# A change to a kernel

A Trainium2 kernel in raw Bass. Each change is traced through the code before it is run; then its result is given, and at the end why.

## The inputs

From the reference program:

~~~python
kernel_name = 'mk_macaron_d1_jaxref_r8_5d2a1e'
~~~

The reference program's inputs, by name, type and shape:

~~~text
L0_attn_x: float32 [1, 1024, 256]
L0_attn_Wq: float32 [256, 2048]
L0_attn_Wk: float32 [256, 2048]
L0_attn_Wv: float32 [256, 2048]
L0_attn_Wproj: float32 [2048, 256]
L0_attn_q_rms_w: float32 [128]
L0_attn_k_rms_w: float32 [128]
L0_attn_subln_w: float32 [128]
L0_ffn_gate_w: float32 [8, 256]
L0_ffn_gate_b: float32 [8]
L0_ffn_w1: bfloat16 [8, 176, 256]
L0_ffn_w2: bfloat16 [8, 256, 176]
L0_ffn_w3: bfloat16 [8, 176, 256]
L0_ffn_sw1: bfloat16 [176, 256]
L0_ffn_sw2: bfloat16 [256, 176]
L0_ffn_sw3: bfloat16 [176, 256]
~~~

## The kernel

This version passes the check below.

~~~python
from contextlib import ExitStack
import numpy as np
import concourse.bass as bass
from concourse import mybir
F32 = mybir.dt.float32
F32R = mybir.dt.float32r
BF16 = mybir.dt.bfloat16
ALU = mybir.AluOpType
ACT = mybir.ActivationFunctionType
AX_X = mybir.AxisListType.X
P = 128
EPS = 1e-5
MASKED = 1e30
LN_FLOOR = 60
BANK = 512
def need(engine, semaphore, count):
    if not isinstance(count, int) or count > 0:
        engine.wait_ge(semaphore, count)
def macaron_kernel(nc, x_in, w_qkv, w_proj, q_w, k_w, y_w, gate_w, gate_b, w_up_a, w_up_b, w_down, out):
    T, C = x_in.shape
    H = w_qkv.shape[0]
    D = P
    E = gate_w.shape[1]
    J = w_down.shape[0]
    INTER = J // (E + 1)
    TB = T // P
    CC = C // P
    JT = -(-J // P)
    JPAD = JT * P
    JTAIL = J - (JT - 1) * P
    HB = TB // 2
    HT = T // 2
    assert (T, C, D) == (1024, 256, 128) and HT == BANK
    SLOPE = [2.0 ** (-8.0 / H * (h + 1)) for h in range(2)]
    SLOPE_STEP = 2.0 ** (-8.0 / H * 2)
    QSCALE = -float(D) ** -0.5
    CHUNKS = [[(c, min(4, t + 1 - c)) for c in range(0, t + 1, 4)] for t in range(TB)]
    FIRST = [sum(len(CHUNKS[u]) for u in range(t)) for t in range(TB)]
    NCH = sum(len(c) for c in CHUNKS)
    with ExitStack() as ctx:
        def sb(name, shape, dt=F32):
            return ctx.enter_context(nc.sbuf_tensor(name, shape, dt))
        def sem(name):
            return ctx.enter_context(nc.semaphore(name))
        x = sb("x", [P, TB, C])
        xT_hi = sb("xT_hi", [P, CC, T], F32R)
        xT_lo = sb("xT_lo", [P, CC, T], F32R)
        ident = sb("ident", [P, P])
        ROW_AT = [18, 12, 15, 8, 0, 15, 8, 0]
        srow = sb("srow", [P, 21 * P])
        xn = srow[:, 0:TB * C].rearrange("p (b c) -> p b c", c=C)
        stage_a = srow[:, 0:TB * C].bitcast(BF16)[:, 0:CC * J].rearrange("p (c j) -> p c j", c=CC)
        PAIR_AT = [8, 0, 8, 0]
        pT_hi = sb("pT_hi", [P, 14, 2 * P], F32R)
        pT_lo = sb("pT_lo", [P, 14, 2 * P], F32R)
        qkv = sb("qkv", [P, TB, 3 * D])
        sq = sb("sq", [P, HB, 2 * D])
        qT_hi = sb("qT_hi", [P, 2, T], F32R)
        qT_lo = sb("qT_lo", [P, 2, T], F32R)
        kT = sb("kT", [P, 2, 2, T], F32R)
        kT_hi, kT_lo = kT[:, 0, :, :], kT[:, 1, :, :]
        v_hi = sb("v_hi", [P, 2, TB, D], F32R)
        v_lo = sb("v_lo", [P, 2, TB, D], F32R)
        raw = sb("raw", [P, 2 * (CC * 3 * D + C)])
        wraw = raw[:, 0:2 * CC * 3 * D].rearrange("p (a c d) -> p a c d", a=2, c=CC)
        wpraw = raw[:, 2 * CC * 3 * D:].rearrange("p (a c) -> p a c", a=2)
        stage_d = raw[:, :].bitcast(BF16)[:, 0:JT * C].rearrange("p (t c) -> p t c", t=JT)
        w_hi = sb("w_hi", [P, CC, 3 * D], F32R)
        w_lo = sb("w_lo", [P, CC, 3 * D], F32R)
        wp_hi = sb("wp_hi", [P, C], F32R)
        wp_lo = sb("wp_lo", [P, C], F32R)
        alibi = sb("alibi", [P, 2, T])
        stage_b = alibi[:, :, :].rearrange("p a t -> p (a t)").bitcast(BF16)[:, 0:CC * J].rearrange(
            "p (c j) -> p c j", c=CC)
        yT_hi = sb("yT_hi", [P, T], F32R)
        yT_lo = sb("yT_lo", [P, T], F32R)
        ysq = sb("ysq", [P, T])
        up_a = sb("up_a", [P, CC, JPAD], F32R)
        up_b = sb("up_b", [P, CC, JPAD], F32R)
        down = kT[:, :, :, :].rearrange("p a b t -> p (a b t)")[:, 0:JT * C].rearrange("p (t c) -> p t c", t=JT)
        expert_of = sb("expert_of", [P, JPAD], F32R)
        cwT = qT_hi[:, 0, :]
        gt, eq = (ysq[:, k * TB * E * E:(k + 1) * TB * E * E].rearrange("p (b f) -> p b f", f=E) for k in range(2))
        flat = qkv[:, :, :].rearrange("p b d -> p (b d)")
        ff_s = flat[:, 0:2 * BANK].rearrange("p (r t) -> p r t", r=2)
        ff_m = flat[:, 2 * BANK:4 * BANK].rearrange("p (r t) -> p r t", r=2)
        ff_h = flat[:, 4 * BANK:6 * BANK].rearrange("p (r t) -> p r t", r=2)
        HRING = 3
        hT_hi, hT_lo = (t[:, 0:2 * HRING, :].rearrange("p a t -> p (a t)").rearrange("p (r t) -> p r t", t=BANK)
                        for t in (pT_hi, pT_lo))
        cw_rows = sq[:, :, :].rearrange("p a (r e) -> p (a r) e", e=P)
        expert_f = ysq
        bn = sb("bn", [P, TB, 6])
        mv = sb("mv", [P, TB, 2])
        lnv = sb("lnv", [P, TB])
        rstd = sb("rstd", [P, TB])
        qk_ss = sb("qk_ss", [P, 2, HB * 2])
        qk_ln = sb("qk_ln", [P, 2, HB * 2])
        qk_r = sb("qk_r", [P, 2, HB * 2])
        y_e = sb("y_e", [P, TB])
        y_t = sb("y_t", [P, TB])
        y_ln = sb("y_ln", [P, TB])
        y_f = sb("y_f", [P, TB])
        ones = sb("ones", [P, 1])
        neg_max = sb("neg_max", [P, 2, TB])
        row_sum = sb("row_sum", [P, 2, TB])
        q_w_sb = sb("q_w_sb", [P, 1])
        q_scale = sb("q_scale", [P, 1])
        k_scale = sb("k_scale", [P, 1])
        y_scale = sb("y_scale", [P, 1])
        epst = sb("epst", [P, 1])
        slope_step = sb("slope_step", [P, 1])
        carrier = sb("carrier", [P, 1])
        gw = sb("gw", [P, CC, E])
        gw2 = sb("gw2", [P, CC, 2 * E], F32R)
        gb = sb("gb", [P, TB * E])
        lower = sb("lower", [P, E, E])
        R = {n: sb("r_" + n, [P, TB * E]) for n in
             ("z", "a", "u", "w", "lw", "d", "i", "rd", "v", "sp", "L", "mn", "s", "b")}
        R |= {"rank": R["d"], "cw": R["w"]}
        ps = ctx.enter_context(nc.psum_tensor("ps", [P, 8, BANK], F32))
        PT_BANK, M_BANK = 2, 4
        Y_BANK = (7, 6)
        X_BANK = (6, 7)
        A_BANK, B_BANK, G_BANK, ACC_BANK = 0, 2, 4, 6
        scores = ps[:, 0:2, :].rearrange("p a t -> p (a t)")
        y_sums = ps[:, X_BANK[0], 0:TB]
        s_x = [sem(f"s_x{i}") for i in range(2)]
        s_small = sem("s_small")
        s_in_a, s_in_b, s_in_d = sem("s_in_a"), sem("s_in_b"), sem("s_in_d")
        s_w = [sem(f"s_w{i}") for i in range(2)]
        s_wp = [sem(f"s_wp{i}") for i in range(2)]
        s_expert = sem("s_expert")
        s_out = sem("s_out")
        s_zeroed, s_const = sem("s_zeroed"), sem("s_const")
        s_cwzero, s_cwone = sem("s_cwzero"), sem("s_cwone")
        s_escratch, s_eof, s_dist, s_cast_d = sem("s_escratch"), sem("s_eof"), sem("s_dist"), sem("s_cast_d")
        s_alibi = sem("s_alibi")
        s_sq, s_qkn = sem("s_sq"), sem("s_qkn")
        s_wlo, s_wplo = sem("s_wlo"), sem("s_wplo")
        s_cast_a = sem("s_cast_a")
        s_lnv, s_rstd, s_xThi = sem("s_lnv"), sem("s_rstd"), sem("s_xThi")
        s_rt_act, s_cwhi = sem("s_rt_act"), sem("s_cwhi")
        s_silu, s_hhi = sem("s_silu"), sem("s_hhi")
        s_exp, s_pthi, s_row = sem("s_exp"), sem("s_pthi"), sem("s_row")
        s_qkln, s_qkr, s_xhi, s_vhi = sem("s_qkln"), sem("s_qkr"), sem("s_xhi"), sem("s_vhi")
        s_yhi, s_ysq, s_yln, s_yf = sem("s_yhi"), sem("s_ysq"), sem("s_yln"), sem("s_yf")
        s_whi, s_wphi = sem("s_whi"), sem("s_wphi")
        s_cast_b, s_gw, s_qs = sem("s_cast_b"), sem("s_gw"), sem("s_qs")
        s_bn, s_mv, s_xn, s_xTlo = sem("s_bn"), sem("s_mv"), sem("s_xn"), sem("s_xTlo")
        s_rt_dve, s_cwT = sem("s_rt_dve"), sem("s_cwT")
        s_m, s_h, s_hlo, s_acc = sem("s_m"), sem("s_h"), sem("s_hlo"), sem("s_acc")
        s_ttr, s_ptlo, s_qkss, s_xlo = sem("s_ttr"), sem("s_ptlo"), sem("s_qkss"), sem("s_xlo")
        s_ylo, s_ye, s_yt, s_vlo, s_pjadd = sem("s_ylo"), sem("s_ye"), sem("s_yt"), sem("s_vlo"), sem("s_pjadd")
        s_xtr, s_logit, s_cwtr = sem("s_xtr"), sem("s_logit"), sem("s_cwtr")
        s_a, s_b, s_g, s_down = sem("s_a"), sem("s_b"), sem("s_g"), sem("s_down")
        s_scored, s_pt, s_pv, s_qkv = sem("s_scored"), sem("s_pt"), sem("s_pv"), sem("s_qkv")
        s_xt, s_pj, s_yss = sem("s_xt"), sem("s_pj"), sem("s_yss")
        RT_DVE, RT_ACT = 22, 5
        block = ctx.enter_context(nc.Block())
        KB, QB, KA, QA = range(4)
        def xuse(i, pos):
            return 2 + 4 * i + pos
        def pair_part(pT, t, b0, nb):
            at = PAIR_AT[t // 2] + b0
            return pT[:, at:at + nb, (t % 2) * P:(t % 2 + 1) * P]
        def chunk_bank(t, c, nb):
            return ps[:, PT_BANK + (FIRST[t] + c) % 2, 0:nb * P].rearrange("p (b k) -> p b k", k=P)
        def half_columns(half):
            return slice(half * HT, (half + 1) * HT)
        def run_heads(engine, body):
            for i in (-1, 0, 1):
                body(i, i // 2, i % 2)
            with engine.Fori(1, H // 2 - 1) as it:
                body(2 * it, it, 0)
                body(2 * it + 1, it, 1)
            for i in (H - 2, H - 1, H):
                body(i, i // 2, i % 2)
        def parts(i):
            if not isinstance(i, int):
                return True, True, True, True
            return 0 <= i < H, i + 1 < H, i >= 1, i + 2 < H
        @block.sync
        def _(sp):
            def load_down():
                sp.dma_start(stage_d[:, 0:JT - 1, :],
                             w_down[0:(JT - 1) * P, :].rearrange("(t p) c -> p t c", p=P)).then_inc(s_in_d, 16)
            def load_down_tail():
                sp.dma_start(stage_d[0:JTAIL, JT - 1, :], w_down[(JT - 1) * P:, :]).then_inc(s_in_d, 16)
            sp.dma_start(x[:, 0:HB, :], x_in[0:HT, :].rearrange("(b p) c -> p b c", p=P)).then_inc(s_x[0], 16)
            sp.dma_start(x[:, HB:, :], x_in[HT:, :].rearrange("(b p) c -> p b c", p=P)).then_inc(s_x[1], 16)
            for dst, src in ((gw[:, :, :], gate_w.rearrange("(c p) e -> p c e", p=P)), (gb[:, :], gate_b),
                             (q_w_sb[:, :], q_w), (k_scale[:, :], k_w), (y_scale[:, :], y_w)):
                sp.dma_start(dst, src).then_inc(s_small, 16)
            sp.dma_start(stage_b, w_up_b.rearrange("(c p) j -> p c j", p=P)).then_inc(s_in_b, 16)
            load_down()
            sp.wait_ge(s_zeroed, 3)
            load_down_tail()
            sp.wait_ge(s_xtr, 4)
            sp.dma_start(stage_a, w_up_a.rearrange("(c p) j -> p c j", p=P)).then_inc(s_in_a, 16)
            sp.wait_ge(s_eof, 2)
            sp.dma_start(expert_of[32:32 + E + 1, :].bitcast(F32), expert_of[0:E + 1, :].bitcast(F32)).then_inc(s_expert, 16)
            def load_w(n, slot):
                need(sp, s_wlo, n - 1)
                sp.dma_start(wraw[:, slot, :, :], w_qkv[n, :, :, :]).then_inc(s_w[slot], 16)
            def load_wp(n, slot):
                need(sp, s_wplo, n - 1)
                sp.dma_start(wpraw[:, slot, :], w_proj[n, :, :]).then_inc(s_wp[slot], 16)
            sp.wait_ge(s_cast_d, 1)
            for n in range(2):
                load_w(n, n)
                load_wp(n, n)
            for n in (2, 3):
                load_w(n, n % 2)
            with sp.Fori(2, H // 2) as it:
                for slot in range(2):
                    load_w(2 * it + slot, slot)
                    load_wp(2 * it + slot - 2, slot)
            for n in (H - 2, H - 1):
                load_wp(n, n % 2)
            sp.wait_ge(s_zeroed, 4)
            load_down()
            load_down_tail()
            for half in range(2):
                sp.wait_ge(s_acc, 2 * 3 + 2 * half)
                sp.dma_start(out[half * HT:(half + 1) * HT, :].rearrange("(b p) c -> p b c", p=P),
                             x[:, half * HB:(half + 1) * HB, :]).then_inc(s_out, 16)
            sp.wait_ge(s_out, 32)
        @block.gpsimd
        def _(pool):
            pool.memset(ident[:, :], 0.0).then_inc(s_zeroed, 1)
            pool.wait_ge(s_zeroed, 1)
            pool.affine_select(out=ident[:, :], in_=ident[:, :], compare_op=ALU.not_equal, fill=1.0, base=0,
                               pattern=[[-1, P]], channel_multiplier=1).then_inc(s_const, 1)
            pool.memset(epst[:, :], EPS).then_inc(s_const, 1)
            pool.memset(slope_step[:, :], SLOPE_STEP)
            pool.memset(ones[:, :], 1.0)
            pool.memset(lower[:, :, :], 1.0).then_inc(s_zeroed, 1)
            pool.wait_ge(s_zeroed, 2)
            pool.affine_select(out=lower[:, :, :], in_=lower[:, :, :], compare_op=ALU.is_gt, fill=0.0, base=0,
                               pattern=[[1, E], [-1, E]], channel_multiplier=0).then_inc(s_const, 1)
            pool.memset(up_a[:, :, J:JPAD].bitcast(F32), 0.0)
            pool.memset(up_b[:, :, J:JPAD].bitcast(F32), 0.0)
            pool.memset(stage_d[:, JT - 1, :], 0.0).then_inc(s_zeroed, 1)
            def clear_combine_rows(f):
                need(pool, s_qkss, 2 * H * f)
                pool.memset(cw_rows[:, :, :], 0.0).then_inc(s_cwzero, 1)
                pool.wait_ge(s_cwzero, f + 1)
                for r in (0, 32):
                    last = pool.memset(cw_rows[:, :, r + E:r + E + 1], 1.0)
                last.then_inc(s_cwone, 1)
            clear_combine_rows(0)
            for n, lo in enumerate(range(0, JPAD, T)):
                k = min(T, JPAD - lo)
                need(pool, s_eof, n)
                pool.memset(expert_f[:, 0:k], 1.0).then_inc(s_escratch, 1)
                pool.wait_ge(s_escratch, 2 * n + 1)
                pool.affine_select(out=expert_f[:, 0:k], in_=expert_f[:, 0:k], compare_op=ALU.is_ge, fill=0.0,
                                   base=lo, pattern=[[1, k]], channel_multiplier=-INTER).then_inc(s_escratch, 1)
                pool.wait_ge(s_escratch, 2 * n + 2)
                pool.affine_select(out=expert_of[:, lo:lo + k], in_=expert_f[:, 0:k], compare_op=ALU.is_ge, fill=0.0,
                                   base=INTER - 1 - lo, pattern=[[-1, k]], channel_multiplier=INTER).then_inc(s_eof, 1)
            pool.wait_ge(s_in_d, 32)
            pool.tensor_copy(down[:, :, :], stage_d[:, :, :]).then_inc(s_cast_d, 1)
            pool.wait_ge(s_cast_b, 1)
            dist = alibi[:, 1, :]
            pool.iota(dist, pattern=[[-1, T]], base=T - P, channel_multiplier=1,
                      allow_small_or_imprecise_dtypes=True).then_inc(s_dist, 1)
            pool.wait_ge(s_dist, 1)
            pool.affine_select(out=dist, in_=dist, compare_op=ALU.is_ge, fill=MASKED, base=T - P,
                               pattern=[[-1, T]], channel_multiplier=1).then_inc(s_dist, 1)
            pool.wait_ge(s_dist, 2)
            pool.tensor_scalar(alibi[:, 0, :], dist, SLOPE[0], None, ALU.mult).then_inc(s_alibi, 1)
            pool.tensor_scalar(dist, dist, SLOPE[1], None, ALU.mult).then_inc(s_alibi, 1)
            def split_w(n, slot):
                pool.wait_ge(s_whi, n + 1)
                pool.tensor_tensor(w_lo[:, :, :], wraw[:, slot, :, :], w_hi[:, :, :].bitcast(F32), ALU.subtract)\
                    .then_inc(s_wlo, 1)
            def square_qk(n, half):
                pool.wait_ge(s_row, TB * n + HB * (half + 1))
                need(pool, s_qkss, 2 * n + half)
                qk = qkv[:, half * HB:(half + 1) * HB, 0:2 * D]
                pool.tensor_tensor(sq[:, :, :], qk, qk, ALU.mult).then_inc(s_sq, 1)
            def scale_qk(n, half):
                pool.wait_ge(s_qkr, 2 * n + half + 1)
                qk = qkv[:, half * HB:(half + 1) * HB, 0:2 * D].rearrange("p b (a d) -> p b a d", a=2)
                r = qk_r[:, half, :].rearrange("p (b a) -> p b a", a=2).unsqueeze(3).to_broadcast([P, HB, 2, D])
                pool.tensor_tensor(qk, qk, r, ALU.mult).then_inc(s_qkn, 1)
            split_w(0, 0)
            step_t = slope_step[:, :]
            def body(i, it, par):
                att, nxt, prev, after = parts(i)
                n = i + 1
                if prev and nxt:
                    pool.wait_ge(s_ttr, TB * i)
                    pool.tensor_tensor(alibi[:, 1 - par, :], alibi[:, 1 - par, :], step_t.to_broadcast([P, T]), ALU.mult)\
                        .then_inc(s_alibi, 1)
                if nxt:
                    square_qk(n, 0)
                if prev:
                    pool.wait_ge(s_wphi, i)
                    pool.tensor_tensor(wp_lo[:, :], wpraw[:, 1 - par, :], wp_hi[:, :].bitcast(F32), ALU.subtract)\
                        .then_inc(s_wplo, 1)
                if nxt:
                    scale_qk(n, 0)
                    square_qk(n, 1)
                    scale_qk(n, 1)
                if after:
                    split_w(i + 2, par)
            run_heads(pool, body)
            pool.wait_ge(s_wlo, H)
            pool.wait_ge(s_wplo, H)
            pool.memset(stage_d[:, JT - 1, :], 0.0).then_inc(s_zeroed, 1)
            clear_combine_rows(1)
            pool.wait_ge(s_scored, TB * H)
            pool.wait_ge(s_in_d, 64)
            pool.tensor_copy(down[:, :, :], stage_d[:, :, :]).then_inc(s_cast_d, 1)
        @block.scalar
        def _(act):
            def layer_norm(k):
                act.wait_ge(s_mv, k + 1)
                act.activation(lnv[:, :], mv[:, :, 1], ACT.Ln, bias=epst[:, :]).then_inc(s_lnv, 1)
                act.wait_ge(s_lnv, k + 1)
                act.activation(rstd[:, :], lnv[:, :], ACT.Exp, scale=-0.5).then_inc(s_rstd, 1)
                for half in range(2):
                    for c in range(CC):
                        act.wait_ge(s_xtr, 4 * k + 2 * half + c + 1)
                        act.activation(xT_hi[:, c, half * HT:(half + 1) * HT], ps[:, 2 * half + c, :], ACT.Copy)\
                            .then_inc(s_xThi, 1)
            def ffn(f):
                base = RT_DVE * f
                for n, (name, src, func, scale, after_dve) in enumerate((
                        ("a", "z", ACT.Abs, 1.0, 2), ("u", "a", ACT.Exp, -1.0, 2), ("lw", "w", ACT.Ln, 1.0, 3),
                        ("L", "sp", ACT.Ln, 1.0, 12), ("s", "L", ACT.Exp, 0.5, 14))):
                    act.wait_ge(s_rt_dve, base + after_dve)
                    if n == 1:
                        act.wait_ge(s_rt_act, RT_ACT * f + 1)
                    act.activation(R[name][:, :], R[src][:, :], func, scale=scale).then_inc(s_rt_act, 1)
                act.preload_act_table_set("silu_and_others")
                act.wait_ge(s_cwtr, f + 1)
                act.activation(cwT[:, :], ps[:, G_BANK:G_BANK + 2, :].rearrange("p a t -> p (a t)"), ACT.Copy)\
                    .then_inc(s_cwhi, 1)
                def hi(g):
                    act.wait_ge(s_h, g + 1)
                    need(act, s_down, g - HRING + 1)
                    act.activation(hT_hi[:, g % HRING, :], ff_h[:, g % 2, :], ACT.Copy).then_inc(s_hhi, 1)
                for u in range(2 * JT):
                    g = 2 * JT * f + u
                    act.wait_ge(s_a, g + 1)
                    need(act, s_m, g - 1)
                    act.activation(ff_s[:, g % 2, :], ps[:, A_BANK + g % 2, :], ACT.Silu).then_inc(s_silu, 1)
                    if u:
                        hi(g - 1)
                hi(2 * JT * (f + 1) - 1)
            act.preload_act_table_set("natural_log_exp_and_others")
            layer_norm(0)
            act.wait_ge(s_in_a, 16)
            act.activation(up_a[:, :, 0:J], stage_a, ACT.Copy).then_inc(s_cast_a, 1)
            ffn(0)
            act.preload_act_table_set("natural_log_exp_and_others")
            layer_norm(1)
            def split_w(n, slot, use):
                act.wait_ge(s_w[slot], 16 * (use + 1))
                need(act, s_qkv, TB * n)
                act.activation(w_hi[:, :, :], wraw[:, slot, :, :], ACT.Copy).then_inc(s_whi, 1)
            def exp(i, par, t):
                act.wait_ge(s_ttr, TB * i + t + 1)
                row = srow[:, P * ROW_AT[t]:P * (ROW_AT[t] + t + 1)]
                act.activation(row, row, ACT.Exp, bias=neg_max[:, par, t:t + 1], scale=-1.0,
                               accum_out=row_sum[:, par, t:t + 1]).then_inc(s_exp, 1)
            def qkv_row(n, tb):
                act.wait_ge(s_qkv, TB * n + tb + 1)
                if tb == 0:
                    need(act, s_vlo, n)
                act.activation(qkv[:, tb, :], ps[:, M_BANK + tb % 2, 0:3 * D], ACT.Copy).then_inc(s_row, 1)
            def pt_hi(i, t):
                for c, (b0, nb) in enumerate(CHUNKS[t]):
                    ch = NCH * i + FIRST[t] + c
                    act.wait_ge(s_pt, ch + 1)
                    act.activation(pair_part(pT_hi, t, b0, nb), chunk_bank(t, c, nb), ACT.Copy).then_inc(s_pthi, 1)
            def x_hi(use, half, dst, scale):
                act.wait_ge(s_xt, use + 1)
                act.activation(dst, ps[:, X_BANK[half], :], ACT.Copy, scale=scale[:, :]).then_inc(s_xhi, 1)
            def half_of(tile, par, half):
                return tile[:, par, half * HT:(half + 1) * HT]
            def qk_rsqrt(n, half):
                act.wait_ge(s_qkss, 2 * n + half + 1)
                act.activation(qk_ln[:, half, :], qk_ss[:, half, :], ACT.Ln, scale=1.0 / D, bias=epst[:, :])\
                    .then_inc(s_qkln, 1)
                act.wait_ge(s_qkln, 2 * n + half + 1)
                act.activation(qk_r[:, half, :], qk_ln[:, half, :], ACT.Exp, scale=-0.5).then_inc(s_qkr, 1)
            def y_hi(h, half):
                act.wait_ge(s_pv, 2 * h + half + 1)
                need(act, s_pj, 4 * (h - 1) + 2 * half + 2)
                act.activation(yT_hi[:, half_columns(half)], ps[:, Y_BANK[half], :], ACT.Copy, scale=y_scale[:, :])\
                    .then_inc(s_yhi, 1)
                need(act, s_yss, h)
                act.activation(ysq[:, half_columns(half)], ps[:, Y_BANK[half], :], ACT.Square).then_inc(s_ysq, 1)
            def y_rsqrt(h):
                act.wait_ge(s_yt, h + 1)
                act.activation(y_ln[:, :], y_t[:, :], ACT.Ln).then_inc(s_yln, 1)
                act.wait_ge(s_yln, h + 1)
                act.activation(y_f[:, :], y_ln[:, :], ACT.Exp, scale=-0.5).then_inc(s_yf, 1)
            split_w(0, 0, 0)
            act.wait_ge(s_qs, 1)
            def body(i, it, par):
                att, nxt, prev, after = parts(i)
                n = i + 1
                for t in range(TB):
                    if att:
                        pt_hi(i, t)
                    if att and t < 2:
                        dst, pos, scale = ((kT_hi, KB, k_scale), (qT_hi, QB, q_scale))[t]
                        x_hi(xuse(i, pos), 1, half_of(dst, par, 1), scale)
                    if nxt and t < HB:
                        qkv_row(n, 2 * t)
                        qkv_row(n, 2 * t + 1)
                    if att and t < TB - 2:
                        exp(i, par, t + 2)
                    if nxt and t >= TB - 2:
                        exp(n, 1 - par, t - (TB - 2))
                    if prev and t == 1:
                        wp_use = it - 1 + (par + 1) // 2
                        act.wait_ge(s_wp[1 - par], 16 * (wp_use + 1))
                        need(act, s_pj, 4 * (i - 1))
                        act.activation(wp_hi[:, :], wpraw[:, 1 - par, :], ACT.Copy).then_inc(s_wphi, 1)
                    if prev and t == 2:
                        y_hi(i - 1, 1)
                    if prev and t == 3:
                        y_rsqrt(i - 1)
                    if nxt and t == 3:
                        qk_rsqrt(n, 0)
                    if nxt and t == 4:
                        act.activation(v_hi[:, 1 - par, :, :], qkv[:, :, 2 * D:3 * D], ACT.Copy).then_inc(s_vhi, 1)
                        x_hi(xuse(i, KA), 0, half_of(kT_hi, 1 - par, 0), k_scale)
                    if nxt and t == 5:
                        qk_rsqrt(n, 1)
                        x_hi(xuse(i, QA), 0, half_of(qT_hi, 1 - par, 0), q_scale)
                    if after and t == 5:
                        split_w(i + 2, par, it + 1)
                    if att and t == 6:
                        y_hi(i, 0)
            run_heads(act, body)
            layer_norm(2)
            ffn(1)
        @block.vector
        def _(dve):
            dve.wait_ge(s_const, 3)
            dve.wait_ge(s_small, 80)
            dve.tensor_copy(gw2[:, :, 0:E], gw[:, :, :]).then_inc(s_gw, 1)
            dve.tensor_scalar(q_scale[:, :], q_w_sb[:, :], QSCALE, None, ALU.mult).then_inc(s_qs, 1)
            dve.wait_ge(s_gw, 1)
            dve.tensor_tensor(gw2[:, :, E:2 * E], gw[:, :, :], gw2[:, :, 0:E].bitcast(F32), ALU.subtract)\
                .then_inc(s_gw, 1)
            def layer_norm(k):
                for tb in range(TB):
                    if k == 0 and tb % HB == 0:
                        dve.wait_ge(s_x[tb // HB], 16)
                    last = dve.bn_stats(bn[:, tb, :], x[:, tb, :])
                last.then_inc(s_bn, 1)
                dve.wait_ge(s_bn, k + 1)
                for tb in range(TB):
                    last = dve.bn_aggr(mv[:, tb, :], bn[:, tb, :])
                last.then_inc(s_mv, 1)
                dve.wait_ge(s_rstd, k + 1)
                for tb in range(TB):
                    dve.tensor_scalar(xn[:, tb, :], x[:, tb, :], mv[:, tb, 0:1], rstd[:, tb:tb + 1],
                                      ALU.subtract, ALU.mult).then_inc(s_xn, 1)
                for half in range(2):
                    for c in range(CC):
                        dve.wait_ge(s_xThi, 4 * k + 2 * half + c + 1)
                        dst = (slice(None), c, slice(half * HT, (half + 1) * HT))
                        dve.tensor_tensor(xT_lo[dst], ps[:, 2 * half + c, :], xT_hi[dst].bitcast(F32), ALU.subtract)\
                            .then_inc(s_xTlo, 1)
            def ffn(f):
                steps = [RT_DVE * f]
                def step(instruction, wait=True):
                    instruction.then_inc(s_rt_dve, 1)
                    steps[0] += 1
                    if wait:
                        dve.wait_ge(s_rt_dve, steps[0])
                def after_act(n):
                    dve.wait_ge(s_rt_act, RT_ACT * f + n)
                r = {name: tile[:, :] for name, tile in R.items()}
                logits = ps[:, G_BANK, 0:TB * 2 * E].rearrange("p (b e) -> p b e", b=TB)
                by_block = R["v"][:, :].rearrange("p (b e) -> p b e", b=TB)
                dve.wait_ge(s_logit, f + 1)
                step(dve.tensor_copy(by_block, logits[:, :, E:2 * E]))
                step(dve.tensor_tensor(R["z"][:, :].rearrange("p (b e) -> p b e", b=TB), logits[:, :, 0:E],
                                       by_block, ALU.add))
                after_act(2)
                step(dve.tensor_scalar(r["w"], r["u"], 1.0, None, ALU.add))
                step(dve.tensor_scalar(r["d"], r["w"], -1.0, None, ALU.add))
                step(dve.tensor_scalar(r["i"], r["d"], 0.0, None, ALU.is_equal))
                step(dve.tensor_tensor(r["d"], r["d"], r["i"], ALU.add))
                step(dve.reciprocal(r["rd"], r["d"]))
                after_act(3)
                step(dve.tensor_tensor(r["lw"], r["lw"], r["i"], ALU.add))
                step(dve.tensor_tensor(r["v"], r["u"], r["lw"], ALU.mult))
                step(dve.tensor_tensor(r["v"], r["v"], r["rd"], ALU.mult))
                step(dve.scalar_tensor_tensor(r["sp"], r["z"], 0.0, r["v"], ALU.max, ALU.add))
                step(dve.tensor_scalar(r["sp"], r["sp"], 2.0 ** -LN_FLOOR, None, ALU.max))
                step(dve.tensor_scalar(r["mn"], r["z"], LN_FLOOR * float(np.log(2.0)), 0.0, ALU.add, ALU.min))
                after_act(4)
                step(dve.tensor_tensor(r["L"], r["L"], r["mn"], ALU.add))
                after_act(5)
                step(dve.tensor_tensor(r["b"], r["s"], gb[:, :], ALU.add))
                b = R["b"][:, :].rearrange("p (b e) -> p b e", b=TB)
                other = b.unsqueeze(2).to_broadcast([P, TB, E, E])
                own = b.unsqueeze(3).to_broadcast([P, TB, E, E])
                gt4, eq4 = (t[:, :, :].rearrange("p (b e) f -> p b e f", b=TB) for t in (gt, eq))
                dve.wait_ge(s_eof, 2)
                step(dve.tensor_tensor(gt4, other, own, ALU.is_gt), wait=False)
                step(dve.tensor_tensor(eq4, other, own, ALU.is_equal))
                first = lower[:, :, :].rearrange("p e f -> p (e f)").unsqueeze(1).to_broadcast([P, TB, E * E])
                eq3 = eq[:, :, :].rearrange("p (b e) f -> p b (e f)", b=TB)
                step(dve.tensor_tensor(eq3, eq3, first, ALU.mult))
                step(dve.tensor_tensor(gt[:, :, :], gt[:, :, :], eq[:, :, :], ALU.add))
                step(dve.tensor_reduce(r["rank"], gt[:, :, :], AX_X, ALU.add))
                step(dve.scalar_tensor_tensor(r["cw"], r["rank"], 2.0, r["s"], ALU.is_lt, ALU.mult))
                dve.wait_ge(s_cwone, f + 1)
                cw = R["cw"][:, :].rearrange("p (b e) -> p b e", b=TB)
                dve.tensor_copy(cw_rows[:, :, 0:E], cw)
                step(dve.tensor_copy(cw_rows[:, :, 32:32 + E], cw), wait=False)
                assert steps[0] == RT_DVE * (f + 1)
                dve.wait_ge(s_cwhi, f + 1)
                low = cwT[32:64, :]
                dve.tensor_tensor(low, ps[32:64, G_BANK:G_BANK + 2, :].rearrange("p a t -> p (a t)"),
                                  low.bitcast(F32), ALU.subtract).then_inc(s_cwT, 1)
                def lo(g):
                    dve.wait_ge(s_hhi, g + 1)
                    dve.tensor_tensor(hT_lo[:, g % HRING, :], ff_h[:, g % 2, :],
                                      hT_hi[:, g % HRING, :].bitcast(F32), ALU.subtract).then_inc(s_hlo, 1)
                def add_half(half):
                    dve.wait_ge(s_down, 2 * JT * f + JT * (half + 1))
                    for k in range(2):
                        rows = x[:, half * HB + 2 * k:half * HB + 2 * k + 2, :].rearrange("p b c -> p (b c)")
                        dve.scalar_tensor_tensor(rows, ps[:, ACC_BANK + k, :], 0.5, rows, ALU.mult, ALU.add)\
                            .then_inc(s_acc, 1)
                for u in range(2 * JT):
                    g = 2 * JT * f + u
                    dve.wait_ge(s_silu, g + 1)
                    dve.wait_ge(s_b, g + 1)
                    need(dve, s_h, g - 1)
                    dve.tensor_tensor(ff_m[:, g % 2, :], ps[:, B_BANK + g % 2, :], ff_s[:, g % 2, :], ALU.mult)\
                        .then_inc(s_m, 1)
                    dve.wait_ge(s_m, g + 1)
                    dve.wait_ge(s_g, g + 1)
                    need(dve, s_hlo, g - 1)
                    dve.tensor_tensor(ff_h[:, g % 2, :], ps[:, G_BANK + g % 2, :], ff_m[:, g % 2, :], ALU.mult)\
                        .then_inc(s_h, 1)
                    if u:
                        lo(g - 1)
                    if u == JT + 1:
                        add_half(0)
                lo(2 * JT * (f + 1) - 1)
                add_half(1)
            layer_norm(0)
            dve.wait_ge(s_in_b, 16)
            dve.tensor_copy(up_b[:, :, 0:J], stage_b).then_inc(s_cast_b, 1)
            ffn(0)
            dve.wait_ge(s_acc, 4)
            layer_norm(1)
            def bias_and_min(i, par, t):
                dve.wait_ge(s_scored, TB * i + t + 1)
                if t == 0:
                    dve.wait_ge(s_alibi, i + 1)
                u = t - 3
                need(dve, s_pt, NCH * i + FIRST[u] + len(CHUNKS[u]) if u >= 0
                     else NCH * (i - 1) + FIRST[TB + u] + len(CHUNKS[TB + u]))
                dve.memset(carrier[:, :], 0.0)
                k = P * (t + 1)
                dve.tensor_tensor_reduce(out=srow[:, P * ROW_AT[t]:P * ROW_AT[t] + k], in0=scores[:, 0:k], in1=alibi[:, par, T - k:T],
                                         scale=1.0, scalar=3e38, op0=ALU.add, op1=ALU.min,
                                         accum_out=neg_max[:, par, t:t + 1]).then_inc(s_ttr, 1)
            def pt_lo(i, t):
                for c, (b0, nb) in enumerate(CHUNKS[t]):
                    ch = NCH * i + FIRST[t] + c
                    dve.wait_ge(s_pthi, ch + 1)
                    dve.tensor_tensor(pair_part(pT_lo, t, b0, nb), chunk_bank(t, c, nb),
                                      pair_part(pT_hi, t, b0, nb).bitcast(F32), ALU.subtract).then_inc(s_ptlo, 1)
            def x_lo(use, half, dst, hi, scale):
                dve.wait_ge(s_xhi, use + 1)
                dve.scalar_tensor_tensor(dst, ps[:, X_BANK[half], :], scale[:, :], hi.bitcast(F32), ALU.mult, ALU.subtract)\
                    .then_inc(s_xlo, 1)
            def half_of(tile, par, half):
                return tile[:, par, half * HT:(half + 1) * HT]
            def qk_sum(n, half):
                dve.wait_ge(s_sq, 2 * n + half + 1)
                dve.tensor_reduce(qk_ss[:, half, :], sq[:, :, :].rearrange("p b (a d) -> p (b a) d", a=2), AX_X,
                                  ALU.add).then_inc(s_qkss, 1)
            def y_lo(h, half):
                dve.wait_ge(s_yhi, 2 * h + half + 1)
                dve.wait_ge(s_ysq, 2 * h + half + 1)
                dst = (slice(None), half_columns(half))
                dve.scalar_tensor_tensor(yT_lo[dst], ps[:, Y_BANK[half], :], y_scale[:, :], yT_hi[dst].bitcast(F32),
                                         ALU.mult, ALU.subtract).then_inc(s_ylo, 1)
            def y_norm(h, par):
                sums = row_sum[:, par, :]
                dve.scalar_tensor_tensor(y_e[:, :], sums, EPS, sums, ALU.mult, ALU.mult).then_inc(s_ye, 1)
                dve.wait_ge(s_yss, h + 1)
                dve.wait_ge(s_ye, h + 1)
                dve.scalar_tensor_tensor(y_t[:, :], y_sums, 1.0 / D, y_e[:, :],
                                         ALU.mult, ALU.add).then_inc(s_yt, 1)
            def add_projection(h, u):
                dve.wait_ge(s_pj, 4 * h + u + 1)
                if u == 0:
                    dve.wait_ge(s_yf, h + 1)
                for k in range(2):
                    rows = x[:, 2 * u + k, :]
                    last = dve.scalar_tensor_tensor(rows, ps[:, M_BANK + u % 2, k * C:(k + 1) * C],
                                                    y_f[:, 2 * u + k:2 * u + k + 1], rows, ALU.mult, ALU.add)
                last.then_inc(s_pjadd, 1)
            def body(i, it, par):
                att, nxt, prev, after = parts(i)
                n = i + 1
                for t in range(TB):
                    if att:
                        pt_lo(i, t)
                    if att and t < 2:
                        lo, hi, pos, scale = ((kT_lo, kT_hi, KB, k_scale), (qT_lo, qT_hi, QB, q_scale))[t]
                        x_lo(xuse(i, pos), 1, half_of(lo, par, 1), half_of(hi, par, 1), scale)
                    if att and t < TB - 2:
                        bias_and_min(i, par, t + 2)
                    if nxt and t >= TB - 2:
                        bias_and_min(n, 1 - par, t - (TB - 2))
                    if prev and t == 2:
                        y_lo(i - 1, 1)
                    if nxt and t == 2:
                        qk_sum(n, 0)
                    if prev and t == 3:
                        y_norm(i - 1, 1 - par)
                    if nxt and t == 4:
                        dve.wait_ge(s_vhi, n + 1)
                        dve.tensor_tensor(v_lo[:, 1 - par, :, :], qkv[:, :, 2 * D:3 * D],
                                          v_hi[:, 1 - par, :, :].bitcast(F32), ALU.subtract).then_inc(s_vlo, 1)
                        x_lo(xuse(i, KA), 0, half_of(kT_lo, 1 - par, 0), half_of(kT_hi, 1 - par, 0), k_scale)
                        qk_sum(n, 1)
                    if nxt and t == 5:
                        x_lo(xuse(i, QA), 0, half_of(qT_lo, 1 - par, 0), half_of(qT_hi, 1 - par, 0), q_scale)
                    if att and t == 6:
                        y_lo(i, 0)
                    if prev and t >= HB:
                        add_projection(i - 1, t - HB)
            run_heads(dve, body)
            dve.wait_ge(s_pjadd, 4 * H)
            layer_norm(2)
            ffn(1)
        @block.tensor
        def _(pe):
            pe.wait_ge(s_const, 3)
            def layer_norm(k):
                for half in range(2):
                    pe.wait_ge(s_xn, TB * k + HB * (half + 1))
                    for c in range(CC):
                        for b in range(HB):
                            last = pe.transpose(ps[:, 2 * half + c, b * P:(b + 1) * P],
                                                xn[:, half * HB + b, c * P:(c + 1) * P], ident[:, :])
                        last.then_inc(s_xtr, 1)
            def ffn(f):
                pe.wait_ge(s_xTlo, 4 * (f * 2 + 1))
                pe.wait_ge(s_gw, 2)
                for tb in range(TB):
                    for n, (c, part) in enumerate((c, part) for c in range(CC) for part in (xT_hi, xT_lo)):
                        last = pe.matmul(ps[:, G_BANK, tb * 2 * E:(tb + 1) * 2 * E], part[:, c, tb * P:(tb + 1) * P],
                                         gw2[:, c, :], start=n == 0, stop=n == 3)
                last.then_inc(s_logit, 1)
                def product(bank, weights, jt, half):
                    for n, (c, part) in enumerate((c, part) for c in range(CC) for part in (xT_hi, xT_lo)):
                        last = pe.matmul(ps[:, bank, :], weights[:, c, jt * P:(jt + 1) * P],
                                         part[:, c, half * HT:(half + 1) * HT], start=n == 0, stop=n == 3)
                    return last
                def combine_rows():
                    pe.wait_ge(s_rt_dve, RT_DVE * (f + 1))
                    for tb in range(TB):
                        last = pe.transpose(ps[:, G_BANK + tb // HB, (tb % HB) * P:(tb % HB + 1) * P],
                                            cw_rows[:, tb, :], ident[:, :])
                    last.then_inc(s_cwtr, 1)
                    pe.wait_ge(s_expert, 16)
                    pe.wait_ge(s_cwT, f + 1)
                def up(g, half, jt):
                    if g == 0:
                        pe.wait_ge(s_cast_a, 1)
                        pe.wait_ge(s_cast_b, 1)
                    need(pe, s_silu, g - 1)
                    product(A_BANK + g % 2, up_a, jt, half).then_inc(s_a, 1)
                    need(pe, s_m, g - 1)
                    product(B_BANK + g % 2, up_b, jt, half).then_inc(s_b, 1)
                def spread(g, half, jt):
                    need(pe, s_h, g - 1)
                    pe.matmul(ps[:, G_BANK + g % 2, :], expert_of[:, jt * P:(jt + 1) * P],
                              cwT[:, half * HT:(half + 1) * HT], start=True, stop=True).then_inc(s_g, 1)
                def back(g, half, jt):
                    if jt == 0 and half == 0:
                        pe.wait_ge(s_cast_d, f + 1)
                    if jt == 0:
                        need(pe, s_acc, 2 * (2 * f + half))
                    pe.wait_ge(s_hlo, g + 1)
                    for b in range(HB):
                        for part in (hT_hi, hT_lo):
                            last = pe.matmul(ps[:, ACC_BANK + b // 2, (b % 2) * C:(b % 2 + 1) * C],
                                             part[:, g % HRING, b * P:(b + 1) * P], down[:, jt, :],
                                             start=jt == 0 and part is hT_hi and b % 2 == 0,
                                             stop=jt == JT - 1 and part is hT_lo, skip_group_check=True)
                    last.then_inc(s_down, 1)
                units = [(2 * JT * f + JT * half + jt, half, jt) for half in range(2) for jt in range(JT)]
                for n, unit in enumerate(units):
                    up(*unit)
                    if n == 1:
                        combine_rows()
                        spread(*units[0])
                    if n:
                        spread(*unit)
                    if n >= 2:
                        back(*units[n - 2])
                back(*units[-2])
                back(*units[-1])
            layer_norm(0)
            ffn(0)
            layer_norm(1)
            pe.wait_ge(s_xTlo, 8)
            def score(i, par, t):
                if t == 0:
                    pe.wait_ge(s_xlo, xuse(i - 1, QA) + 1)
                if t == HB:
                    pe.wait_ge(s_xlo, xuse(i, QB) + 1)
                need(pe, s_ttr, TB * i + t)
                q = slice(t * P, (t + 1) * P)
                for c0 in range(0, t + 1, 4):
                    k = slice(c0 * P, min(t + 1, c0 + 4) * P)
                    for n, (a, b) in enumerate(((qT_hi, kT_hi), (qT_hi, kT_lo), (qT_lo, kT_hi))):
                        last = pe.matmul(scores[:, k], a[:, par, q], b[:, par, k], start=n == 0, stop=n == 2)
                last.then_inc(s_scored, 1)
            def project_qkv(n, tb):
                if tb == 0:
                    pe.wait_ge(s_wlo, n + 1)
                if tb < 2:
                    need(pe, s_pjadd, 4 * (n - 2) - 1 + tb)
                else:
                    need(pe, s_row, TB * n + tb - 1)
                last_of = 3 * CC - 1
                m = 0
                for c in range(CC):
                    for a, b in ((xT_hi, w_hi), (xT_hi, w_lo), (xT_lo, w_hi)):
                        last = pe.matmul(ps[:, M_BANK + tb % 2, 0:3 * D], a[:, c, tb * P:(tb + 1) * P], b[:, c, :],
                                         start=m == 0, stop=m == last_of)
                        m += 1
                last.then_inc(s_qkv, 1)
            def transpose_p(i, t):
                pe.wait_ge(s_exp, TB * i + t + 1)
                for c, (b0, nb) in enumerate(CHUNKS[t]):
                    need(pe, s_ptlo, NCH * i + FIRST[t] + c - 1)
                    for b in range(nb):
                        last = pe.transpose(ps[:, PT_BANK + (FIRST[t] + c) % 2, b * P:(b + 1) * P],
                                            srow[:, (ROW_AT[t] + b0 + b) * P:(ROW_AT[t] + b0 + b + 1) * P],
                                            ident[:, :])
                    last.then_inc(s_pt, 1)
            def values(i, par, u, part, has_next=True):
                if part == 0:
                    if u == 0:
                        pe.wait_ge(s_vlo, i + 1)
                        pe.wait_ge(s_xlo, xuse(i, QB) + 1)
                    if u == 2:
                        pe.wait_ge(s_xlo, xuse(i, QA) + 1 if has_next else xuse(i, QB) + 1)
                        need(pe, s_yt, i)
                    t = 2 * u + 1
                    pe.wait_ge(s_ptlo, NCH * i + FIRST[t] + len(CHUNKS[t]))
                blocks = 2 * u + 2
                for s in range(part * (u + 1), (part + 1) * (u + 1)):
                    first = P if s == blocks - 1 else 0
                    out_ = ps[:, Y_BANK[u // 2], (u % 2) * 2 * P + first:(u % 2 + 1) * 2 * P]
                    for m, (a, b) in enumerate(((v_hi, pT_hi), (v_hi, pT_lo), (v_lo, pT_hi))):
                        last = pe.matmul(out_, a[:, par, s, :], b[:, PAIR_AT[u] + s, first:],
                                         start=s == 0 and m == 0, stop=s == blocks - 1 and m == 2,
                                         skip_group_check=True)
                if u % 2 and part:
                    last.then_inc(s_pv, 1)
            def sum_squares(h):
                pe.wait_ge(s_ylo, 2 * (h + 1))
                for b in range(TB):
                    last = pe.matmul(y_sums[:, b:b + 1], ysq[:, b * P:(b + 1) * P], ones[:, :],
                                     start=True, stop=True)
                last.then_inc(s_yss, 1)
            def transpose_half(use, half, ready, count, blocks):
                pe.wait_ge(ready, count)
                need(pe, s_xlo, use)
                for b, block_ in enumerate(blocks):
                    last = pe.transpose(ps[:, X_BANK[half], b * P:(b + 1) * P], block_, ident[:, :])
                last.then_inc(s_xt, 1)
            def qk_blocks(half, which):
                return [qkv[:, half * HB + b, which * D:(which + 1) * D] for b in range(HB)]
            def project_y(h, q, rows):
                if q == 0:
                    pe.wait_ge(s_wplo, h + 1)
                if q < 2:
                    need(pe, s_row, rows + q)
                else:
                    need(pe, s_pjadd, 4 * h + q - 1)
                for k in range(2):
                    b = 2 * q + k
                    for m, (a, w) in enumerate(((yT_hi, wp_hi), (yT_hi, wp_lo), (yT_lo, wp_hi))):
                        last = pe.matmul(ps[:, M_BANK + q % 2, k * C:(k + 1) * C], a[:, b * P:(b + 1) * P], w[:, :],
                                         start=m == 0, stop=m == 2)
                last.then_inc(s_pj, 1)
            def body(i, it, par):
                att, nxt, prev, after = parts(i)
                n = i + 1
                for t in range(TB):
                    if att:
                        transpose_p(i, t)
                    if att and t < 2:
                        if t == 0:
                            need(pe, s_ylo, 2 * (i - 1) + 1)
                        transpose_half(xuse(i, (KB, QB)[t]), 1, s_qkn, 2 * i + 2, qk_blocks(1, 1 - t))
                    if att and t < TB - 2:
                        score(i, par, t + 2)
                    if nxt and t < HB:
                        project_qkv(n, 2 * t)
                    if prev and t < 2:
                        values(i - 1, 1 - par, 3, t)
                    if att and t > 1:
                        values(i, par, (t - 2) // 2, t % 2, nxt)
                    if nxt and t < HB:
                        project_qkv(n, 2 * t + 1)
                    if nxt and t >= TB - 2:
                        score(n, 1 - par, t - (TB - 2))
                    if prev and t == 3:
                        sum_squares(i - 1)
                    if nxt and t in (4, 5):
                        if prev and t == 4:
                            pe.wait_ge(s_yt, i)
                        transpose_half(xuse(i, (KA, QA)[t - 4]), 0, s_qkn, 2 * n + 1, qk_blocks(0, 5 - t))
                    if prev and t >= HB:
                        project_y(i - 1, t - HB, TB * n + 7 if nxt else TB * H - 1)
            run_heads(pe, body)
            layer_norm(2)
            ffn(1)
def kernel(**inputs):
    import concourse.bacc as bacc
    from concourse.bass_utils import run_bass_kernel_spmd
    g = {k.removeprefix("L0_"): np.asarray(v) for k, v in inputs.items()}
    x = g["attn_x"]
    _, T, C = x.shape
    H, D = 16, P
    E = g["ffn_gate_w"].shape[0]
    def heads(w):
        return w.reshape(C // P, P, H, D).transpose(2, 1, 0, 3)
    def columns(w, shared):
        return np.concatenate([w.reshape(-1, C), shared], axis=0).T
    arrays = {
        "x_in": x.reshape(T, C),
        "w_qkv": np.concatenate([heads(g["attn_Wq"]), heads(g["attn_Wk"]), heads(g["attn_Wv"])], axis=3),
        "w_proj": g["attn_Wproj"].reshape(H, D, C),
        "q_w": g["attn_q_rms_w"].reshape(D, 1),
        "k_w": g["attn_k_rms_w"].reshape(D, 1),
        "y_w": g["attn_subln_w"].reshape(D, 1),
        "gate_w": g["ffn_gate_w"].T,
        "gate_b": np.tile(g["ffn_gate_b"], (P, T // P)),
        "w_up_a": columns(g["ffn_w1"], g["ffn_sw1"]),
        "w_up_b": columns(g["ffn_w3"], g["ffn_sw3"]),
        "w_down": np.concatenate([g["ffn_w2"].transpose(0, 2, 1).reshape(-1, C), g["ffn_sw2"].T], axis=0),
    }
    arrays = {k: np.ascontiguousarray(v) for k, v in arrays.items()}
    nc = bacc.Bacc("TRN2", target_bir_lowering=False, num_devices=1)
    aps = [nc.dram_tensor(k, v.shape, mybir.dt.from_np(v.dtype), kind="ExternalInput").ap() for k, v in arrays.items()]
    out = nc.dram_tensor("out", (T, C), F32, kind="ExternalOutput").ap()
    macaron_kernel(nc, *aps, out)
    result = run_bass_kernel_spmd(nc, [arrays], core_ids=[0])
    return result.results[0]["out"].reshape(x.shape)
~~~

## The check

Each version is built for the chip and then run in the instruction-level simulator with its race detector on. The run must end, and the outputs must be finite and agree with the reference within bounds. A version can fail by a data race, a semaphore race, a deadlock, NaN or inf, wrong values, a read of memory that it has not written, or a refusal by the build. The simulator fills memory that was never written with NaN and refuses most reads of bytes that still belong to an earlier tile. The race detector takes semaphore waits and drains, with what follows from them, as order. Queue order serves between TensorE's matmuls and transposes, except in the row-tile case below; on another engine it does not order a compute instruction's write after an earlier compute instruction's read, whatever the distance. It also counts as data races, when nothing orders them, two engines on one PSUM bank and 32-partition quadrant, reads included; two matmuls from different row tiles of one tiling mode into one bank and quadrant; and two Pool instructions in which different Q7 cores both read or both write the same 16 partitions, the cores being counted from each operand's start partition. A wait on an engine's compute instruction covers its earlier compute instructions. Most reads of SBUF or PSUM bytes last written under another tensor's name are refused, padding included.

## Change 1, to the kernel above

~~~diff
--- before.py
+++ after.py
@@ -412,6 +412,9 @@
                     if att and t < 2:
                         dst, pos, scale = ((kT_hi, KB, k_scale), (qT_hi, QB, q_scale))[t]
                         x_hi(xuse(i, pos), 1, half_of(dst, par, 1), scale)
+                    if nxt and t in (4, 5):
+                        dst, pos, scale = ((kT_hi, KA, k_scale), (qT_hi, QA, q_scale))[t - 4]
+                        x_hi(xuse(i, pos), 0, half_of(dst, 1 - par, 0), scale)
                     if nxt and t < HB:
                         qkv_row(n, 2 * t)
                         qkv_row(n, 2 * t + 1)
@@ -428,14 +431,11 @@
                         y_hi(i - 1, 1)
                     if prev and t == 3:
                         y_rsqrt(i - 1)
-                    if nxt and t == 3:
+                    if nxt and t == 2:
                         qk_rsqrt(n, 0)
                     if nxt and t == 4:
                         act.activation(v_hi[:, 1 - par, :, :], qkv[:, :, 2 * D:3 * D], ACT.Copy).then_inc(s_vhi, 1)
-                        x_hi(xuse(i, KA), 0, half_of(kT_hi, 1 - par, 0), k_scale)
-                    if nxt and t == 5:
                         qk_rsqrt(n, 1)
-                        x_hi(xuse(i, QA), 0, half_of(qT_hi, 1 - par, 0), q_scale)
                     if after and t == 5:
                         split_w(i + 2, par, it + 1)
                     if att and t == 6:
@@ -620,6 +620,9 @@
                     if att and t < 2:
                         lo, hi, pos, scale = ((kT_lo, kT_hi, KB, k_scale), (qT_lo, qT_hi, QB, q_scale))[t]
                         x_lo(xuse(i, pos), 1, half_of(lo, par, 1), half_of(hi, par, 1), scale)
+                    if nxt and t in (4, 5):
+                        lo, hi, pos, scale = ((kT_lo, kT_hi, KA, k_scale), (qT_lo, qT_hi, QA, q_scale))[t - 4]
+                        x_lo(xuse(i, pos), 0, half_of(lo, 1 - par, 0), half_of(hi, 1 - par, 0), scale)
                     if att and t < TB - 2:
                         bias_and_min(i, par, t + 2)
                     if nxt and t >= TB - 2:
@@ -634,10 +637,7 @@
                         dve.wait_ge(s_vhi, n + 1)
                         dve.tensor_tensor(v_lo[:, 1 - par, :, :], qkv[:, :, 2 * D:3 * D],
                                           v_hi[:, 1 - par, :, :].bitcast(F32), ALU.subtract).then_inc(s_vlo, 1)
-                        x_lo(xuse(i, KA), 0, half_of(kT_lo, 1 - par, 0), half_of(kT_hi, 1 - par, 0), k_scale)
                         qk_sum(n, 1)
-                    if nxt and t == 5:
-                        x_lo(xuse(i, QA), 0, half_of(qT_lo, 1 - par, 0), half_of(qT_hi, 1 - par, 0), q_scale)
                     if att and t == 6:
                         y_lo(i, 0)
                     if prev and t >= HB:
@@ -812,6 +812,10 @@
                         if t == 0:
                             need(pe, s_ylo, 2 * (i - 1) + 1)
                         transpose_half(xuse(i, (KB, QB)[t]), 1, s_qkn, 2 * i + 2, qk_blocks(1, 1 - t))
+                    if nxt and t == 4:
+                        if prev:
+                            pe.wait_ge(s_yt, i)
+                        transpose_half(xuse(i, KA), 0, s_qkn, 2 * n + 1, qk_blocks(0, 1))
                     if att and t < TB - 2:
                         score(i, par, t + 2)
                     if nxt and t < HB:
@@ -826,10 +830,8 @@
                         score(n, 1 - par, t - (TB - 2))
                     if prev and t == 3:
                         sum_squares(i - 1)
-                    if nxt and t in (4, 5):
-                        if prev and t == 4:
-                            pe.wait_ge(s_yt, i)
-                        transpose_half(xuse(i, (KA, QA)[t - 4]), 0, s_qkn, 2 * n + 1, qk_blocks(0, 5 - t))
+                    if nxt and t == 4:
+                        transpose_half(xuse(i, QA), 0, s_qkn, 2 * n + 1, qk_blocks(0, 0))
                     if prev and t >= HB:
                         project_y(i - 1, t - HB, TB * n + 7 if nxt else TB * H - 1)
             run_heads(pe, body)
~~~

### Trace

1. The diff, hunk by hunk.
   - ACT: `x_hi` for KA (t=4) and QA (t=5) moves before `qkv_row` and `exp`. It touches `kT_hi`/`qT_hi`, bank 6, `s_xt`, `s_xhi`.
   - ACT: `qk_rsqrt(n, 0)` moves from t=3 to t=2, and `qk_rsqrt(n, 1)` from t=5 to the end of t=4, after `v_hi`. They touch `qk_ss`, `qk_ln`, `qk_r`, `s_qkln`, `s_qkr`.
   - DVE: `x_lo` for KA and QA moves before `bias_and_min`. It touches `kT_lo`/`qT_lo`, bank 6, `s_xlo`.
   - DVE: the old `x_lo` calls are removed at t=4 and t=5.
   - PE: the KA transposes with `wait_ge(s_yt, i)` move before `score(i, par, 6)`.
   - PE: the QA transposes move from t=5 to t=4, after `values`.

2. Can the early `qk_rsqrt(n, 0)` at ACT t=2 hang? It waits for `s_qkss >= 2n+1`. DVE issues `qk_sum(n, 0)` at t=2, which needs `s_sq >= 2n+1`. Pool's `square_qk(n, 0)` needs `s_row >= 8n+4`, and rows 0 to 3 are written at ACT t=0 and t=1. DVE before it needs `pt_hi(i, 2)`, `score(i, 4)` and `y_hi(i-1, 1)`, and the ACT parts all precede the rsqrt. Middle trip i=4, n=5: `s_row` 44, `s_sq` 11, `s_qkss` 11. No cycle.

3. Can KA at PE t=4 hang? It waits for `s_yt >= i`, given by `y_norm(i-1)` at DVE t=3, which needs `sum_squares(i-1)` at PE t=3. It waits for `s_qkn >= 2n+1`, which needs the `s_qkr` from ACT t=2. `need(pe, s_xlo, use)` with use 4i+4 is met by QB's `x_lo` at DVE t=1. At ACT t=4, `pt_hi(i, 4)` comes first and then `x_hi` waits for `s_xt >= 4i+5`; `transpose_p(i, 4)` precedes KA on PE. This closes.

4. QA at PE t=4 needs `s_xlo >= 4i+5`, the KA `x_lo`. DVE reaches it after `pt_lo(i, 4)`, and ACT's `x_hi` precedes `exp(i, par, 6)`. Neither needs PE work behind QA. Between them PE runs `score(i, par, 6)`, needing `s_ttr` 8i+6 from DVE t=3, and `values(i, par, 1, 0)`, needing `pt_lo` of t=3. ACT takes QA at t=5 as `s_xt` 4i+6. The order KB, QB, KA, QA is kept on all three engines.

5. Bank 6: does KA overwrite something live? `y_hi(i-1, 1)`, `y_lo(i-1, 1)` and the `y_sums` read by `y_norm` are all behind `s_yt >= i`. The next `values` with u=2 waits for `s_xlo` of QA. ACT reads, then DVE after `s_xhi`, then PE after `s_xlo`. No collision. At i=0, prev is false and the wait is skipped; the earlier use of bank 6 is QA of i=-1, covered by `s_xlo`.

6. Are writes into `kT_hi[1-par]` and `qT_hi[1-par]` safe against `score(i-1, 1-par, 7)`? That score is at PE t=5 of the former trip, before the KA transposes, and the `s_xt` wait covers it. `x_lo` follows through `s_xhi`.

7. Second half of the rsqrt: `qk_rsqrt(n, 1)` waits for `s_qkss >= 2n+2`. DVE does `v_lo` after `s_vhi >= n+1`, then `qk_sum(n, 1)`. ACT issues `v_hi` before the rsqrt, so there is no cycle. `square_qk(n, 1)` needs `s_row >= 8n+8`, given at t=3.

8. Which waits went with the moved rsqrt? `qk_rsqrt(n, 0)` holds `act.wait_ge(s_qkln, 2 * n + half + 1)`, a wait of ACT on its own Ln. At t=3 that Ln stood after `qkv_row(n, 7)`, so the wait covered all eight rows before `v_hi` read `qkv[:, :, 2 * D:3 * D]`. At t=2 it stands before rows 6 and 7. Does another wait replace it?

9. Middle trip, i=4: after row 7 ACT issues `pt_hi(4, 4)`. DVE's `pt_lo` waits for that `s_pthi`, then `bias_and_min(4, 0, 6)` raises `s_ttr`, and ACT's `exp` waits for it before `v_hi`. A wait on `pt_hi` covers row 7, so the steady state is ordered. The same chain holds for i=0 and i=14. At i=15 and i=16, nxt is false and no `v_hi` is issued.

10. First trip, i=-1, n=0: att and prev are false, so `pt_hi`, `exp(i, ...)` and `y_hi` are absent. ACT's order is now rows 0 to 5, Ln, Exp, rows 6 and 7, then at t=4 `x_hi` for KA, then `v_hi`. Row 6 only waits for `s_qkv >= 7` and row 7 for `s_qkv >= 8`. The one wait after row 7 and before `v_hi` is the `x_hi` wait `s_xt >= 1`.

11. Does `s_xt >= 1` imply row 7? The PE transposes wait for `s_qkn >= 1`. Pool's `scale_qk(0, 0)` waits for `s_qkr >= 1`, raised at ACT t=2 before row 6. `square_qk(0, 1)`, which waits for `s_row >= 8`, comes after `scale_qk(0, 0)` on Pool. PE's last row wait, for tb=7, is `s_row >= 6`, which covers rows 0 to 5. KA's `need(pe, s_xlo, 0)` is empty. Nothing carries rows 6 and 7 to `v_hi`.

12. Does the queue close it? The Trainium skill says that ScalarE's queue is strict FIFO, but also that a same-engine read after write can be stale without a semaphore, naming a ScalarE accumulator output used as the next scale. It reports that one intervening operation removes this on the Vector engine; for ScalarE it gives no such assurance. Here one `x_hi` intervenes. The check takes semaphore waits and drains as order and exempts only TensorE. The write of `qkv[:, 7, 2D:3D]` and the read by `v_hi` therefore stand unordered.

13. Remaining places: `v_lo` waits for `s_vhi`, an instruction later than rows 6 and 7, so it inherits only what that wait covers. `qkv_row(n, 0)` still waits for `s_vlo`. Operand shapes and memories are unchanged, and no space is added.

14. Weighing: deadlock, bank collision and wrong indexing all closed. What stays open is the prologue read of V rows 6 and 7 by `v_hi` on ACT, whose ordering wait on `s_qkln` moved ahead of the writes. The forecast is a data race in trip i=-1. The doubt is whether the detector accepts a read at that distance behind a write on one queue.

Verdict before the run: it fails with a data race (chance of passing: 27 in 100).

### Result

The version failed with a data race.

~~~text
RaceCondition: Single-core race (core 0)
READ(qkv) without proper synchronization with prior op WRITE(qkv) which is Activation instruction #81, but this READ is only synchronized with Activation instructions through #80.
Prior Instruction I-531 : ACT Activation wait:S[s_qkv]>=7 out=[dt.float32@qkv_set+2304:[[3072, 128], [1, 384]]] in=[dt.float32@ps_set+2048:[[4096, 128], [1, 384]], 0, 1, 0] func=ActivationFunctionType.Copy  update:S[s_row]++1
Current Instruction I-536 : ACT Activation out=[dt.float32r@v_hi_set:[[2048, 128], [1, 1024]]] in=[dt.float32@qkv_set+256:[[3072, 128], [384, 8], [1, 128]], 0, 1, 0] func=ActivationFunctionType.Copy  update:S[s_vhi]++1
~~~

## Trying a fix

Steps 8 to 11 found this fault. Activation #81 is row 7: I-531 waits for `s_qkv` 7 and writes from column 2304, block 6, so it is row 6, #80 or #81 by the message. Lacking is a wait for all `TB` rows before `v_hi` reads.

~~~diff
--- before.py
+++ after.py
@@ -435,4 +435,5 @@
                         qk_rsqrt(n, 0)
                     if nxt and t == 4:
+                        act.wait_ge(s_row, TB * n + TB)
                         act.activation(v_hi[:, 1 - par, :, :], qkv[:, :, 2 * D:3 * D], ACT.Copy).then_inc(s_vhi, 1)
                         qk_rsqrt(n, 1)
~~~

Rows 0 to 7 of head n bring `s_row` to exactly `TB * n + TB`, and all stand before `v_hi` on ACT, so the wait orders rows 6 and 7 and cannot deadlock. At n=0 the count is 8. In later trips it is already covered. `v_lo` inherits the order through `s_vhi`. No space or increment is added. The remaining risk is a second fault in the earlier bank 6 transposes, whose waits appear complete. Chance of passing: 92 in 100.

The patched version passed the check.

The run confirms the added wait in the simulator; the patched version was not run on a chip. The patch cures the fault, keeps every move of the change, and gives up only a possible overlap of row 7's completion with `v_hi` in the first trip. The code shows no second place to mend. In the try's cause, "Activation #81 is row 7" is false: the message gives #81 to the write of I-531, which is row 6.

## Why change 1 failed

The deciding rule comes from the stated check: a read after a write on ACT needs a path of waits or an explicit drain, for queue order alone does not serve between two compute instructions of ACT. Before the change, the wait between Ln and Exp of `qk_rsqrt(n, 0)`, at t=3 behind all eight rows, supplied it.

Harm on a chip is unclear. The Trainium skill says that the queue does not make a same-engine read after write safe, and reports a stale ScalarE accumulator output. That case has no instruction between; here row 7 and `x_hi` stand between row 6 and the read.

The trace in hindsight. The forecast was right, for the real cause. Step 8 found the lost cover, and steps 10 and 11 decided the case for trip i=-1; these steps hold. The result settles the closing doubt of step 14: the detector does report this read, with row 7 and `x_hi` between. The pass with one added wait supports the conclusions on deadlock and bank 6 in steps 2 to 7. Row 7 and `v_hi` as a pair of their own were not tested. No step rested on left-out lines.

To carry over. When a wait, alone or with the instructions around it, is moved earlier past other accesses of its engine, check which later accesses relied on that wait to be ordered after them. Do so especially in the prologue trip, where the conditional instructions that supply other waits are absent.
